# A change to a kernel

A Trainium2 kernel in raw Bass. Each change is traced through the code before it is run; then its result is given, and at the end why.

## The inputs

From the reference program:

~~~python
kernel_name = 'mk_macaron_d1_jaxref_r4_7463c1'
~~~

The reference program's inputs, by name, type and shape:

~~~text
L0_attn_x: float32 [4, 1024, 256]
L0_attn_Wq: float32 [256, 256]
L0_attn_bq: float32 [256]
L0_attn_Wk: float32 [256, 256]
L0_attn_bk: float32 [256]
L0_attn_Wv: float32 [256, 256]
L0_attn_bv: float32 [256]
L0_attn_Wo: float32 [256, 256]
L0_attn_bo: float32 [256]
L0_attn_J_attn: float32 [16, 16, 16]
L0_attn_lambda_attn: float32 []
L0_ffn_Wg: float32 [256, 8]
L0_ffn_W_in: float32 [8, 256, 1024]
L0_ffn_W_out: float32 [8, 512, 256]
~~~

## The kernel

This version passes the check below. Parts that the changes do not touch are left out, as marked.

~~~python
from contextlib import ExitStack
import concourse.bass as bass
from concourse import mybir
F32 = mybir.dt.float32
F32R = mybir.dt.float32r
BF16 = mybir.dt.bfloat16
I32 = mybir.dt.int32
ALU = mybir.AluOpType
ACT = mybir.ActivationFunctionType
AX = mybir.AxisListType
P = 128
BATCH, SEQ, D = 4, 1024, 256
TOK = BATCH * SEQ
NT = TOK // P
KD = D // P
EXP, TOPK, FF = 8, 2, 512
CAP = 1280
ST = CAP // P
KF = FF // P
ROW = D + 1
NOWHERE = 1 << 20
LN_EPS = 1e-5
CHUNKS = [(0, 512), (512, 512), (1024, 256)]
# ... lines 24 to 29 stand in the diff
            self.step_sems[name] = self.sem(name)
        return self.step_sems[name]
    def part(self, eng):
        eng.sem_inc(self.step_sem("parted"), 1)
    def sb(self, name, shape, dt=F32, ctx=None):
# ... lines 35 to 40 stand in the diff
        return [self.sem(f"{prefix}_{n}") for n in names.split()]
def chain(kit, eng, sem):
    def link(ins):
        kit.steps[sem] = kit.steps.get(sem, 0) + 1
        ins.then_inc(kit.step_sem(sem), 1)
        eng.wait_ge(kit.step_sem(sem), kit.steps[sem])
    return link
def constants(kit):
    nc = kit.nc
    c = {
        "ident": kit.sb("ident", [P, P]),
# ... lines 52 to 63 left out
HP = 32
PACK = 6 * HD
KT = SEQ // P
QC = 512
def build_constants(kit, c, x_dram):
    nc = kit.nc
    x_in, = kit.sems("const", "x_in")
    rank_i = kit.sb("rank_i", [P, EXP], I32)
    with nc.Block() as block:
        @block.sync
        def _(sp):
            xv = x_dram.rearrange("(t p) d -> p t d", p=P)
            for q in range(4):
                n = NT // 4
                sp.dma_start(c["x"][:, q * n * D:(q + 1) * n * D].rearrange("p (t d) -> p t d", d=D),
                             xv[:, q * n:(q + 1) * n, :]).then_inc(x_in, 16)
            sp.wait_ge(x_in, 64)
        @block.gpsimd
        def _(pool):
            link = chain(kit, pool, "pool_step")
            for name, v in (("ident", 0.0), ("ident_bf", 0.0), ("before_bf", 1.0), ("ones_bf", 1.0),
                            ("mask", 0.0)):
                link(nc.gpsimd.memset(c[name][:], v))
            for name in ("ident", "ident_bf"):
                link(nc.gpsimd.affine_select(out=c[name][:], in_=c[name][:], compare_op=ALU.not_equal, fill=1.0,
                                             base=0, pattern=[[-1, P]], channel_multiplier=1))
            link(nc.gpsimd.affine_select(out=c["before_bf"][:], in_=c["before_bf"][:], compare_op=ALU.is_ge, fill=0.0,
                                         base=-1, pattern=[[1, P]], channel_multiplier=-1))
            link(nc.gpsimd.affine_select(out=c["mask"][:, QC - P:], in_=c["mask"][:, QC - P:], compare_op=ALU.is_ge,
                                         fill=MASKED, base=0, pattern=[[-1, P]], channel_multiplier=1))
            link(nc.gpsimd.iota(rank_i[:], pattern=[[-1, EXP]], base=EXP, channel_multiplier=0))
            link(nc.gpsimd.tensor_copy(c["rank"][:], rank_i[:]))
def rstd_of(nc, link, mean, rstd, stats, tmp, root_ready, act_ready):
# ... lines 97 to 99 left out
    link(nc.vector.tensor_scalar(mean, mean, 0.5, None, ALU.mult))
    link(nc.vector.tensor_tensor(a, me, mo, ALU.subtract))
    link(nc.vector.tensor_tensor(a, a, a, ALU.mult))
    link(nc.vector.tensor_tensor(b, qe, qo, ALU.add))
    link(nc.vector.tensor_scalar(b, b, 1.0 / D, LN_EPS, ALU.mult, ALU.add))
    nc.vector.scalar_tensor_tensor(ve, a, 0.25, b, ALU.mult, ALU.add).then_inc(root_ready, 1)
    nc.vector.wait_ge(act_ready, 1)
    link(nc.vector.reciprocal(a, rstd))
    link(nc.vector.tensor_tensor(b, a, a, ALU.mult))
# ... lines 109 to 115 stand in the diff
        sb = lambda n, s, dt=F32: kit.sb(f"r{r}_{n}", s, dt, ctx)
        ps = lambda n, s: kit.ps(f"r{r}_{n}", s, ctx)
        wg = sb("wg", [P, KD, EXP])
        blank = sb("blank", [P, ST * ROW])
        stats = sb("stats", [P, NT, 6])
# ... lines 121 to 123 left out
        rows = sb("rows", [P, NT * ROW])
        rows3 = rows[:].rearrange("p (t c) -> p t c", c=ROW)
        xnT = [sb(f"xnT{u}", [P, KD, P]) for u in range(2)]
        logits = sb("logits", [P, NT * EXP])
# ... lines 128 to 132 left out
        cum = sb("cum", [P, TOPK * NT * EXP])
        ahead = sb("ahead", [P, TOPK * NT * EXP])
# ... lines 135 to 137 left out
        dest_i = sb("dest_i", [P, TOPK * NT], I32)
        id_i = sb("id_i", [P, NT], I32)
        den = sb("den", [P, NT])
        tp = [ps(f"tp{u}", [P, KD, P]) for u in range(2)]
        lg_ps = [ps(f"lg{u}", [P, 512]) for u in range(2)]
        within_ps = ps("within", [P, TOPK * NT * EXP])
# ... lines 144 to 157 stand in the diff
                    sp.dma_start(disp[e * CAP:(e + 1) * CAP, :].rearrange("(p j) c -> p (j c)", p=P),
                                 blank[:]).then_inc(filled, 16)
                    n += 1
                if r == 0:
                    zero = blank[:].rearrange("p (j c) -> p j c", c=ROW)[:, 0:8, 0:D]
                    for q in range(TOPK * NT // 8):
                        sp.dma_start(ydram[q * 8 * P:(q + 1) * 8 * P, :].rearrange("(p j) c -> p j c", p=P),
                                     zero).then_inc(filled, 16)
                        n += 1
                sp.wait_ge(filled, 16 * n)
            @block.gpsimd
            def _(pool):
                nc.gpsimd.memset(blank[:], 0.0).then_inc(blank_ready, 1)
                pool.wait_ge(blank_ready, 1)
                nc.gpsimd.memset(blank[:].rearrange("p (j c) -> p j c", c=ROW)[:, :, D].bitcast(I32),
                                 NOWHERE).then_inc(blank_ready, 1)
                nc.gpsimd.iota(id_i[:], pattern=[[P, NT]], base=0, channel_multiplier=1).then_inc(ids_ready, 1)
                pool.wait_ge(routed, 1)
                pool.wait_ge(row_kept, NT + U)
                pool.wait_ge(filled, 16 * (EXP + (8 if r == 0 else 0)))
                for k, sent in enumerate((sent0, sent1)):
                    if k:
                        pool.wait_ge(ids_moved, 1)
                    for t in range(NT):
                        nc.gpsimd.indirect_dma_start(
                            disp, bass.IndirectOffsetOnAxis(ap=dest_i[:, k * NT + t:k * NT + t + 1], axis=0),
                            rows3[:, t, :], None, bounds_check=EXP * CAP - 1, oob_is_err=False).then_inc(sent, 16)
                pool.wait_ge(sent1, 16 * NT)
            @block.vector
            def _(dve):
                link = chain(kit, dve, "dve_step")
                with nc.vector.Fori(0, NT // U) as i:
                    for u in range(U):
                        t = i * U + u
                        nc.vector.bn_stats(stats[:].rearrange("p t s -> p (t s)")[:, bass.ds(t * 6, 6)],
                                           x[:, bass.ds(t * D, D)]).then_inc(stats_done, 1)
                dve.wait_ge(stats_done, NT)
# ... lines 195 to 244 left out
                link(nc.vector.tensor_scalar(dest[:], rk[:], -float(CAP), float(EXP * CAP + NOWHERE), ALU.mult, ALU.add))
                link(nc.vector.tensor_tensor(dest[:], dest[:], slot[:], ALU.add))
                link(nc.vector.scalar_tensor_tensor(dest[:], keep[:], -float(NOWHERE), dest[:], ALU.mult, ALU.add))
                link(nc.vector.tensor_copy(dest_i[:], dest[:].rearrange("p k t -> p (k t)")))
                dve.wait_ge(ids_ready, 1)
                ids = rows3[:, :, D].bitcast(I32)
                nc.vector.tensor_copy(ids, id_i[:]).then_inc(routed, 1)
                link(nc.vector.tensor_tensor(best[:], best[:], keep[:], ALU.mult))
                link(nc.vector.tensor_tensor(den[:], best[:, 0, :], best[:, 1, :], ALU.add))
                link(nc.vector.tensor_scalar(den[:], den[:], 1e-9, None, ALU.max))
                link(nc.vector.reciprocal(den[:], den[:]))
# ... lines 256 to 261 stand in the diff
            def _(act):
                act.wait_ge(root_ready, 1)
                nc.scalar.activation(rstd[:], tmp[2][:], ACT.Sqrt).then_inc(root_done, 1)
                act.sem_inc(logits_done, 2)
                with nc.scalar.Fori(0, NT // U) as i:
                    for u in range(U):
                        t = i * U + u
                        act.wait_ge(tposed, t + 1 + U)
                        act.wait_ge(logits_done, t + 1)
                        nc.scalar.copy(xnT[u % 2][:], tp[u % 2][:]).then_inc(xnT_ready, 1)
# ... lines 272 to 277 stand in the diff
                pe.sem_inc(lg_free, 2)
                pe.sem_inc(xnT_ready, 2)
                def transposes(t, u):
                    pe.wait_ge(normed, t + 1)
                    pe.wait_ge(xnT_ready, t + 1)
                    for k in range(KD):
                        last = nc.tensor.transpose(tp[u % 2][:, k, :], stage[u][:, k * P:(k + 1) * P], c["ident"][:])
                    last.then_inc(tposed, 1)
                def project(t, u):
                    pe.wait_ge(xnT_ready, t + 3)
                    pe.wait_ge(lg_free, t + 1)
                    for k in range(KD):
                        last = nc.tensor.matmul(lg_ps[u % 2][:, 0:EXP], xnT[u % 2][:, k, :], wg[:, k, :],
                                                start=(k == 0), stop=(k == KD - 1))
                    last.then_inc(logits_done, 1)
                with nc.tensor.Fori(0, NT // U) as i:
                    for u in range(U):
                        transposes(i * U + u, u)
                        if u:
                            project(i * U + u - 1, u - 1)
                    project(i * U + U - 1, U - 1)
# ... lines 299 to 313 stand in the diff
        hid = [sb(f"hid{u}", [P, 512]) for u in range(2)]
        h_hi = [sb(f"h_hi{u}", [P, KF, 512], F32R) for u in range(2)]
        h_lo = [sb(f"h_lo{u}", [P, KF, 512], F32R) for u in range(2)]
        res = [sb(f"res{u}", [P, D]) for u in range(4)]
        tp = ps("tp", [P, KD, 512])
        a_ps = [ps(f"a{u}", [P, 512]) for u in range(2)]
# ... lines 320 to 358 stand in the diff
                link = chain(kit, pool, "pool_step")
                for q in range(RB):
# ... lines 361 to 529 stand in the diff
    with ExitStack() as ctx:
        y = [kit.sb(f"c{r}_y{u}", [P, TOPK, U, D], F32, ctx) for u in range(2)]
        mixed, first, stored = kit.sems(f"c{r}", "mixed first stored")
        y_in = kit.sems(f"c{r}_y_in", "0 1")
        with nc.Block() as block:
            @block.sync
            def _(sp):
                yv = ydram.rearrange("(k t p) d -> p k t d", k=TOPK, p=P)
                sp.sem_inc(mixed, 2 * U)
                with nc.sync.Fori(0, NT // U // 2) as i:
                    for u in range(2):
                        s = i * 2 + u
                        sp.wait_ge(mixed, (s + 1) * U)
                        for k in range(TOPK):
                            sp.dma_start(y[u][:, k, :, :], yv[:, k, bass.ds(s * U, U), :]).then_inc(y_in[u], 16)
            @block.vector
            def _(dve):
                with nc.vector.Fori(0, NT // U // 2) as i:
                    for u in range(2):
                        s = i * 2 + u
                        dve.wait_ge(y_in[u], (i + 1) * 16 * TOPK)
                        for k in range(TOPK):
                            if k:
                                dve.wait_ge(first, (s + 1) * U)
                            for v in range(U):
                                t = s * U + v
                                xt = x[:, bass.ds(t * D, D)]
                                nc.vector.scalar_tensor_tensor(
                                    xt, y[u][:, k, v, :], gates[:].rearrange("p k t -> p (k t)")[:, bass.ds(t + k * NT, 1)],
                                    xt, ALU.mult, ALU.add).then_inc(mixed if k else first, 1)
            if out_dram is not None:
                @block.scalar
                def _(act):
                    ov = out_dram.rearrange("(t p) d -> p t d", p=P)
                    with nc.scalar.Fori(0, NT // U) as i:
                        act.wait_ge(mixed, (i + 3) * U)
                        act.dma_start(ov[:, bass.ds(i * U, U), :],
                                      x[:].rearrange("p (t d) -> p t d", d=D)[:, bass.ds(i * U, U), :]).then_inc(stored, 16)
                    act.wait_ge(stored, NT // U * 16)
def project(kit, c, w, packs, v_dram):
    nc, x = kit.nc, c["x"]
    U = QC // P
    with ExitStack() as ctx:
        sb = lambda n, s, dt=F32: kit.sb(f"q_{n}", s, dt, ctx)
# ... lines 574 to 577 left out
        NW = 3 * KD * D
        w_raw = sb("w_raw", [P, NW + KD * P])
        w_hi, w_lo = (sb(n, [P, NW + KD * P], F32R) for n in ("w_hi", "w_lo"))
# ... lines 581 to 589 left out
        tp = ps("tp", [P, KD, QC])
# ... lines 591 to 601 left out
        with nc.Block() as block:
            @block.sync
            def _(sp):
# ... lines 605 to 636 left out
            def _(pool):
                nc.gpsimd.memset(w_raw[:, NW:], 0.0).then_inc(j_zero, 1)
                nc.gpsimd.memset(vals[:], 0.0).then_inc(v_ready, 1)
                pool.wait_ge(v_ready, 1)
                nc.gpsimd.memset(vals[:, :, :, HD:HD + 1], 1.0).then_inc(v_ready, 1)
                with nc.gpsimd.Fori(0, 2 * BATCH) as i:
                    for g in range(KD):
                        for n, (name, hi, lo) in enumerate((("q", Q_HI, Q_LO), ("k", K_HI, K_LO), ("tk", TK_HI, TK_LO))):
                            pool.wait_ge(hi_done, i * 10 + g * 5 + (1, 3, 4)[n])
                            nc.gpsimd.tensor_tensor(pack[g][:, lo, :], full[name][g][:], pack[g][:, hi, :].bitcast(F32),
                                                    ALU.subtract).then_inc(pool_lo, 1)
            @block.vector
            def _(dve):
# ... lines 650 to 695 left out
            def _(act):
# ... lines 697 to 731 left out
                            last = nc.tensor.transpose(tp[:, k, u * P:(u + 1) * P], stage[u][:, k * P:(k + 1) * P], c["ident"][:])
# ... lines 733 to 759 left out
def attend(kit, c, packs, v_dram, o_dram, bo_dram):
# ... lines 761 to 771 left out
    UNITS = [(qt, part) for qt in range(KT) for part in range(1 + (qt >= 4))]
    NU = len(UNITS)
    with ExitStack() as ctx:
        sb = lambda n, s, dt=F32: kit.sb(f"a_{n}", s, dt, ctx)
# ... lines 776 to 788 left out
        o_ps = ps("o", [P, QC])
# ... lines 790 to 808 left out
        with nc.Block() as block:
# ... lines 810 to 860 left out
                def body(i, u, last):
                    g = i * NB + u
                    for s in range(NS):
                        for z, (kt, col, q0, w, lead) in enumerate(on_diagonal(s)):
                            if z == 0:
                                pool.wait_ge(weighed, 2 + g * NS * GH + (s + 1) * GH)
                                kit.part(pool)
                            block_w = wts[(u * NS + s) % 2][:, :, col:col + P]
                            nc.gpsimd.affine_select(out=block_w, in_=block_w, compare_op=ALU.is_ge, fill=0.0, base=0,
                                                    pattern=[[0, GH], [1, P]], channel_multiplier=-1).then_inc(cleared, 1)
# ... lines 871 to 893 left out
                def body(i, u, last):
                    g = i * NB + u
                    for s in range(NS):
                        for j in range(GH):
                            q = s * GH + j
                            if not last:
                                maxima(g + 1, q // 6, (2 * (q % 6), 2 * (q % 6) + 1))
# ... lines 901 to 904 left out
            def _(act):
# ... lines 906 to 917 left out
                def body(i, u, last):
# ... lines 919 to 938 left out
            def _(pe):
# ... lines 940 to 943 left out
                def max_unit(n, ub, h, z):
                    qt, part = UNITS[z]
                    m = n * GH * NU + h * NU + z
                    pe.wait_ge(max_read, m + 1)
                    bank = m_ps[m_b(h, z)]
                    width = (qt + 1) * P - part * QC if part or qt < 4 else QC
                    stream = max(width, 2 * P)
                    last = nc.tensor.matmul(bank[:, 0:stream], qp[ub][0:PACK, h, qt * P:(qt + 1) * P],
# ... lines 952 to 956 left out
                    nc.tensor.transpose(t_ps[0:KT, 0:P], tops[h % 2][:], c["ident"][:]).then_inc(turned, 1)
                def score(g, u, s, j):
# ... lines 959 to 963 left out
                    for kt, col, q0, w, lead in blocks:
                        at = ch * QC + q0
                        last = nc.tensor.matmul(s_ps[q % 2][:, col - lead:col + w], kp[u][:, j, kt * P:(kt + 1) * P],
                                                qp[u][:, j, at - lead:at + w], start=True, stop=True)
                    last.then_inc(scored, 1)
                def mix(g, u, s, blocks, done):
                    ch = STEPS[s][0]
                    for kt, col, q0, w, lead in blocks:
# ... lines 972 to 975 left out
                        for j in range(GH):
                            pe.wait_ge(weighed, 2 + g * NS * GH + s * GH + j + 1)
                            last = nc.tensor.matmul(o_ps[j * HP:(j + 1) * HP, q0:q0 + w], vg[u][:, kt, j, :],
# ... lines 979 to 982 left out
                def body(i, u, last):
# ... lines 984 to 986 left out
                    for s in range(NS):
                        for j in range(GH):
# ... lines 989 to 993 left out
                            if s and j % 2:
                                blocks = STEPS[s - 1][1]
                                cut = (len(blocks) + 1) // 2
                                part = blocks[:cut] if j == 1 else blocks[cut:]
                                if len(blocks) == 1:
                                    part = blocks if j == 3 else []
# ... lines 1000 to 1012 left out
def project_out(kit, c, o_dram, inv_dram, wo_dram):
    nc, x = kit.nc, c["x"]
    U = QC // P
    with ExitStack() as ctx:
# ... lines 1017 to 1025 left out
        with nc.Block() as block:
            @block.sync
            def _(sp):
# ... lines 1029 to 1046 left out
            def _(dve):
# ... lines 1048 to 1068 left out
            def _(pe):
                pe.wait_ge(wo_in, 16)
                pe.sem_inc(y_read, 2)
                with nc.tensor.Fori(0, BATCH) as b:
                    for half in range(2):
                        i = b * 2 + half
                        pe.wait_ge(averaged, i + 1 + 2)
                        for u in range(U):
                            t = i * U + u
                            pe.wait_ge(y_read, t + 1)
                            for k in range(KD):
                                last = nc.tensor.matmul(y_ps[u % 2][:, 0:D], mean[half][:, k, u * P:(u + 1) * P], wo[:, k, :],
                                                        start=(k == 0), stop=(k == KD - 1))
                            last.then_inc(y_done, 1)
def program(nc, x, w, out):
    with ExitStack() as ctx:
        kit = Kit(nc, ctx)
        c = constants(kit)
        gates = kit.sb("gates", [P, TOPK, NT])
        scratch = lambda name, shape: nc.dram_tensor(name, shape, F32, kind="Internal").ap()
        disp = [scratch(f"disp{r}", (EXP * CAP, ROW)) for r in range(2)]
        ydram = scratch("choice_rows", (TOPK * TOK, D))
        spare = scratch("spare", (4, P, 16))
        packs = scratch("packs", (8, BATCH, D, SEQ))
        v_dram = scratch("values", (BATCH * NG, KT, P, GH * HP))
        o_dram = scratch("attended", (BATCH * NG, P, SEQ))
# ... lines 1095 to 1102 stand in the diff
        attend(kit, c, packs, v_dram, o_dram, w["bo"])
        project_out(kit, c, o_dram, inv_dram, w["WoT"])
        mixture(1, out)
_NAMES = ["Wg", "W_in", "W_out", "WqT", "WkT", "WvT", "WoT", "bq", "bk", "bv", "bo", "J", "lam"]
def kernel(**inputs):
    import numpy as np
# ... lines 1109 to 1111 left out
    arrays = {"x": a("L0_attn_x").reshape(TOK, D), "Wg": a("L0_ffn_Wg"), "W_in": a("L0_ffn_W_in"), "W_out": a("L0_ffn_W_out"),
# ... lines 1113 to 1123 left out
~~~

## The check

Each version is built for the chip and then run in the instruction-level simulator with its race detector on. The run must end, and the outputs must be finite and agree with the reference within bounds. A version can fail by a data race, a semaphore race, a deadlock, NaN or inf, wrong values, a read of memory that it has not written, or a refusal by the build. The simulator fills memory that was never written with NaN and refuses most reads of bytes that still belong to an earlier tile. The race detector takes semaphore waits and drains, with what follows from them, as order. Queue order serves between TensorE's matmuls and transposes, except in the row-tile case below; on another engine it does not order a compute instruction's write after an earlier compute instruction's read, whatever the distance. It also counts as data races, when nothing orders them, two engines on one PSUM bank and 32-partition quadrant, reads included; two matmuls from different row tiles of one tiling mode into one bank and quadrant; and two Pool instructions in which different Q7 cores both read or both write the same 16 partitions, the cores being counted from each operand's start partition. A wait on an engine's compute instruction covers its earlier compute instructions. Most reads of SBUF or PSUM bytes last written under another tensor's name are refused, padding included.

## Change 1, to the kernel above

~~~diff
--- before.py
+++ after.py
@@ -24,6 +24,7 @@
 class Kit:
     def __init__(self, nc, ctx):
         self.nc, self.ctx = nc, ctx
+        self.kept = {}
         self.steps, self.step_sems = {}, {}
     def step_sem(self, name):
         if name not in self.step_sems:
@@ -35,6 +36,16 @@
         return (ctx or self.ctx).enter_context(self.nc.sbuf_tensor(name, shape, dt))
     def ps(self, name, shape, ctx=None, dt=F32):
         return (ctx or self.ctx).enter_context(self.nc.psum_tensor(f"{name}_psum", shape, dt))
+    def sems_again(self, prefix, names):
+        if prefix not in self.kept:
+            self.kept[prefix] = self.sems(prefix, names)
+        else:
+            with self.nc.Block() as block:
+                @block.sync
+                def _(sp):
+                    for sem in self.kept[prefix]:
+                        sp.sem_clear(sem)
+        return self.kept[prefix]
     def sem(self, name):
         return self.ctx.enter_context(self.nc.semaphore(name))
     def sems(self, prefix, names):
@@ -109,7 +120,17 @@
     link(nc.vector.tensor_tensor(b, b, ve, ALU.mult))
     link(nc.vector.tensor_scalar(b, b, -0.5, 1.5, ALU.mult, ALU.add))
     link(nc.vector.tensor_tensor(rstd, a, b, ALU.mult))
-def route(kit, c, r, wg_dram, disp, ydram, gates):
+NIN, NOUT = KD * 2 * FF, KF * D
+W_PARTS = [(z * NIN // 2, (z + 1) * NIN // 2) for z in range(2)] + [(NIN, NIN + NOUT)]
+def expert_weights(kit, ctx, r):
+    sb = lambda n, dt=F32: kit.sb(f"e{r}_{n}", [P, NIN + NOUT], dt, ctx)
+    return {"raw": sb("w_raw"), "hi": [sb(f"w_hi{u}", F32R) for u in range(2)], "lo": [sb(f"w_lo{u}", F32R) for u in range(2)]}
+def load_weights(eng, weights, w_in_dram, w_out_dram, e, sem):
+    eng.dma_start(weights["raw"][:, 0:NIN].rearrange("p (k f) -> p k f", k=KD),
+                  w_in_dram.rearrange("e (k p) f -> p (e k) f", p=P)[:, bass.ds(e * KD, KD), :]).then_inc(sem, 16)
+    eng.dma_start(weights["raw"][:, NIN:].rearrange("p (k d) -> p k d", k=KF),
+                  w_out_dram.rearrange("e (k p) d -> p (e k) d", p=P)[:, bass.ds(e * KF, KF), :]).then_inc(sem, 16)
+def route(kit, c, r, wg_dram, w_in_dram, w_out_dram, disp, ydram, gates, weights):
     nc, x = kit.nc, c["x"]
     U = 4
     with ExitStack() as ctx:
@@ -144,14 +165,15 @@
         total_ps = ps("total", [P, TOPK * NT * EXP])
         (wg_in, blank_ready, filled, stats_done, root_ready, root_done, normed, row_kept,
          tposed, xnT_ready, logits_done, lg_free, centred, powered, hot_ready, counted,
-         ids_ready, routed, sent0, ids_moved, sent1) = kit.sems(
-            f"r{r}", "wg_in blank_ready filled stats_done root_ready root_done normed row_kept "
+         ids_ready, routed, sent0, ids_moved, sent1, w_loaded, w_split, w_rest) = kit.sems_again(
+            "route", "wg_in blank_ready filled stats_done root_ready root_done normed row_kept "
             "tposed xnT_ready logits_done lg_free centred powered hot_ready counted "
-            "ids_ready routed sent0 ids_moved sent1")
+            "ids_ready routed sent0 ids_moved sent1 w_loaded w_split w_rest")
         with nc.Block() as block:
             @block.sync
             def _(sp):
                 sp.dma_start(wg[:], wg_dram.rearrange("(k p) e -> p k e", p=P)).then_inc(wg_in, 16)
+                load_weights(nc.sync, weights, w_in_dram, w_out_dram, 0, w_loaded)
                 sp.wait_ge(blank_ready, 2)
                 n = 0
                 for e in range(EXP):
@@ -256,6 +278,9 @@
                 link(nc.vector.tensor_scalar(den[:], den[:], 0.5, None, ALU.mult))
                 for k in range(TOPK):
                     link(nc.vector.tensor_tensor(gates[:, k, :], best[:, k, :], den[:], ALU.mult))
+                dve.wait_ge(w_split, 1)
+                nc.vector.tensor_tensor(weights["lo"][0][:], weights["raw"][:], weights["hi"][0][:].bitcast(F32),
+                                        ALU.subtract).then_inc(w_rest, 1)
                 dve.wait_ge(sent0, 16 * NT)
                 nc.vector.tensor_scalar(ids, ids, TOK, None, ALU.add).then_inc(ids_moved, 1)
             @block.scalar
@@ -272,6 +297,8 @@
                         nc.scalar.copy(rows[:, bass.ds(t * ROW, D)], stage[u][:]).then_inc(row_kept, 1)
                 act.wait_ge(centred, 1)
                 nc.scalar.activation(prob[:], prob[:], ACT.Exp).then_inc(powered, 1)
+                act.wait_ge(w_loaded, 32)
+                nc.scalar.copy(weights["hi"][0][:], weights["raw"][:]).then_inc(w_split, 1)
             @block.tensor
             def _(pe):
                 pe.wait_ge(wg_in, 16)
@@ -299,15 +326,12 @@
                 pe.wait_ge(hot_ready, 1)
                 nc.tensor.matmul(within_ps[:], c["before_bf"][:], hot_bf[:], start=True, stop=True)
                 nc.tensor.matmul(total_ps[:], c["ones_bf"][:], hot_bf[:], start=True, stop=True).then_inc(counted, 1)
-def experts(kit, c, r, w_in_dram, w_out_dram, disp, ydram, spare):
+def experts(kit, c, r, w_in_dram, w_out_dram, disp, ydram, spare, weights):
     nc = kit.nc
     with ExitStack() as ctx:
         sb = lambda n, s, dt=F32: kit.sb(f"e{r}_{n}", s, dt, ctx)
         ps = lambda n, s: kit.ps(f"e{r}_{n}", s, ctx)
-        NIN, NOUT = KD * 2 * FF, KF * D
-        w_raw = sb("w_raw", [P, NIN + NOUT])
-        w_hi = [sb(f"w_hi{u}", [P, NIN + NOUT], F32R) for u in range(2)]
-        w_lo = [sb(f"w_lo{u}", [P, NIN + NOUT], F32R) for u in range(2)]
+        w_raw, w_hi, w_lo = weights["raw"], weights["hi"], weights["lo"]
         slots = [sb(f"slots{u}", [P, ST * ROW]) for u in range(2)]
         s_hi, s_lo = sb("s_hi", [P, KD, CAP], F32R), sb("s_lo", [P, KD, CAP], F32R)
         act_a = [sb(f"act_a{u}", [P, 512]) for u in range(2)]
@@ -320,39 +344,45 @@
         g_ps = [ps(f"g{u}", [P, 512]) for u in range(2)]
         o_ps = [ps(f"o{u}", [P, 512]) for u in range(2)]
         (w_loaded, w_split, w_rest, s_tposed, s_hi_done, s_lo_done, a_done, g_done, gelu_done, hid_done,
-         h_hi_done, h_lo_done, o_done, res_ready, slots_free) = kit.sems(
-            f"e{r}", "w_loaded w_split w_rest s_tposed s_hi_done s_lo_done a_done g_done gelu_done hid_done "
+         h_hi_done, h_lo_done, o_done, res_ready, slots_free) = kit.sems_again(
+            "experts", "w_loaded w_split w_rest s_tposed s_hi_done s_lo_done a_done g_done gelu_done hid_done "
             "h_hi_done h_lo_done o_done res_ready slots_free")
-        slots_in = kit.sems(f"e{r}_slots_in", "0 1")
-        y_sent = kit.sems(f"e{r}_y_sent", "0 1 2 3")
-        NC = len(CHUNKS)
+        slots_in = kit.sems_again("experts_slots_in", "0 1")
+        y_sent = kit.sems_again("experts_y_sent", "0 1 2 3")
+        NC, NW = len(CHUNKS), len(W_PARTS)
         w_in_at = lambda w, k, f: w[:, k * 2 * FF + f * P:k * 2 * FF + (f + 1) * P]
         w_out_at = lambda w, k: w[:, NIN + k * D:NIN + (k + 1) * D]
-        SPLIT0, HID0, O0, RES0, Y0 = 1, 2, 2 * ST, 2, 16
+        HID0, O0, RES0, Y0 = 2, 2 * ST, 2, 16
         RB = len(res)
         sent_in = lambda q, n: len([m for m in range(n) if m % RB == q])
         BODY = 2 * ST
         SENT = sent_in(0, BODY) * 16
         assert all(sent_in(q, BODY) * 16 == SENT for q in range(RB))
         m_ = lambda u, ci, f: (u * NC + ci) * KF + f
+        def in_turn(eng, body):
+            with eng.Fori(0, EXP // 2 - 1) as i:
+                body(i, 0, True)
+                body(i, 1, True)
+            body(EXP // 2 - 1, 0, True)
+            body(EXP // 2 - 1, 1, False)
         with nc.Block() as block:
             @block.sync
             def _(sp):
-                sp.sem_inc(w_rest, SPLIT0)
-                sp.sem_inc(slots_free, 2)
-                w_in_v = w_in_dram.rearrange("e (k p) f -> p (e k) f", p=P)
-                w_out_v = w_out_dram.rearrange("e (k p) d -> p (e k) d", p=P)
+                sp.sem_inc(w_rest, NW)
                 disp_v = disp.rearrange("(q j) c -> q (j c)", j=ST)
-                with nc.sync.Fori(0, EXP // 2) as i:
-                    for u in range(2):
-                        e = i * 2 + u
-                        sp.wait_ge(slots_free, e + 1)
-                        sp.dma_start(slots[u][:], disp_v[bass.ds(e * P, P), :]).then_inc(slots_in[u], 16)
-                        sp.wait_ge(w_rest, e + 1)
-                        sp.dma_start(w_raw[:, 0:NIN].rearrange("p (k f) -> p k f", k=KD),
-                                     w_in_v[:, bass.ds(e * KD, KD), :]).then_inc(w_loaded, 16)
-                        sp.dma_start(w_raw[:, NIN:].rearrange("p (k d) -> p k d", k=KF),
-                                     w_out_v[:, bass.ds(e * KF, KF), :]).then_inc(w_loaded, 16)
+                def load_slots(e, u):
+                    sp.dma_start(slots[u][:], disp_v[bass.ds(e * P, P), :]).then_inc(slots_in[u], 16)
+                def load_next(e, u, first=False):
+                    if not first:
+                        sp.wait_ge(slots_free, e)
+                    load_slots(e, u)
+                    sp.wait_ge(w_rest, e * NW)
+                    load_weights(nc.sync, weights, w_in_dram, w_out_dram, e, w_loaded)
+                load_slots(0, 0)
+                load_next(1, 1, first=True)
+                with nc.sync.Fori(0, EXP // 2 - 1) as i:
+                    load_next(i * 2 + 2, 0)
+                    load_next(i * 2 + 3, 1)
             @block.gpsimd
             def _(pool):
                 last_row = nc.gpsimd.to_reg(TOPK * TOK - 1)
@@ -361,169 +391,197 @@
                     link(nc.gpsimd.memset(res[q][:], 0.0))
                 for q in range(RB):
                     nc.gpsimd.dma_start(spare[q], res[q][:, 0:16]).then_inc(y_sent[q], Y0)
-                with nc.gpsimd.Fori(0, EXP // 2) as i:
-                    for u in range(2):
-                        e = i * 2 + u
-                        def rests(ci):
-                            n = CHUNKS[ci][1]
-                            for f in range(KF):
-                                m = e * NC * KF + ci * KF + f
-                                pool.wait_ge(h_hi_done, m + 1)
-                                hh = h_hi[(u * NC + ci) % 2][:, f, 0:n]
-                                nc.gpsimd.tensor_tensor(h_lo[(u * NC + ci) % 2][:, f, 0:n], hid[m_(u, ci, f) % 2][:, 0:n],
-                                                        hh.bitcast(F32), ALU.subtract).then_inc(h_lo_done, 1)
-                        def send(ci):
-                            c0, n = CHUNKS[ci]
-                            for j in range(c0 // P, (c0 + n) // P):
-                                pool.wait_ge(res_ready, e * ST + j + 1 + RES0)
-                                kit.part(pool)
-                                at = bass.IndirectOffsetOnAxis(
-                                    ap=slots[u][:, j * ROW + D:j * ROW + D + 1].bitcast(I32), axis=0)
-                                nc.gpsimd.indirect_dma_start(ydram, at, res[(u * ST + j) % RB][:], None,
-                                                             bounds_check=last_row,
-                                                             oob_is_err=False).then_inc(y_sent[(u * ST + j) % RB], 16)
-                        pool.wait_ge(w_split, e + 1)
-                        nc.gpsimd.tensor_tensor(w_lo[u][:], w_raw[:], w_hi[u][:].bitcast(F32),
-                                                ALU.subtract).then_inc(w_rest, 1)
-                        rests(0)
-                        rests(1)
-                        send(0)
-                        rests(2)
-                        send(1)
-                        send(2)
-                        for q in range(RB):
-                            pool.wait_ge(y_sent[q], Y0 + i * SENT + sent_in(q, (u + 1) * ST) * 16)
-                        pool.sem_inc(slots_free, 1)
+                def body(i, u, more):
+                    e = i * 2 + u
+                    def rests(ci):
+                        n = CHUNKS[ci][1]
+                        for f in range(KF):
+                            m = e * NC * KF + ci * KF + f
+                            pool.wait_ge(h_hi_done, m + 1)
+                            hh = h_hi[(u * NC + ci) % 2][:, f, 0:n]
+                            nc.gpsimd.tensor_tensor(h_lo[(u * NC + ci) % 2][:, f, 0:n], hid[m_(u, ci, f) % 2][:, 0:n],
+                                                    hh.bitcast(F32), ALU.subtract).then_inc(h_lo_done, 1)
+                    def send(ci):
+                        c0, n = CHUNKS[ci]
+                        for j in range(c0 // P, (c0 + n) // P):
+                            pool.wait_ge(res_ready, e * ST + j + 1 + RES0)
+                            kit.part(pool)
+                            at = bass.IndirectOffsetOnAxis(
+                                ap=slots[u][:, j * ROW + D:j * ROW + D + 1].bitcast(I32), axis=0)
+                            nc.gpsimd.indirect_dma_start(ydram, at, res[(u * ST + j) % RB][:], None,
+                                                         bounds_check=last_row,
+                                                         oob_is_err=False).then_inc(y_sent[(u * ST + j) % RB], 16)
+                    rests(0)
+                    for q in range(RB):
+                        pool.wait_ge(y_sent[q], Y0 + i * SENT + sent_in(q, u * ST) * 16)
+                    pool.sem_inc(slots_free, 1)
+                    rests(1)
+                    send(0)
+                    rests(2)
+                    send(1)
+                    send(2)
+                in_turn(nc.gpsimd, body)
+                for q in range(RB):
+                    pool.wait_ge(y_sent[q], Y0 + EXP // 2 * SENT)
             @block.vector
             def _(dve):
                 dve.sem_inc(o_done, O0)
-                with nc.vector.Fori(0, EXP // 2) as i:
-                    for u in range(2):
-                        e = i * 2 + u
-                        def slots_lo(ci):
-                            c0, n = CHUNKS[ci]
-                            dve.wait_ge(s_hi_done, e * NC + ci + 1)
-                            nc.vector.tensor_tensor(s_lo[:, :, c0:c0 + n], tp[:, :, 0:n],
-                                                    s_hi[:, :, c0:c0 + n].bitcast(F32),
-                                                    ALU.subtract).then_inc(s_lo_done, 1)
-                        def hidden(ci):
-                            n = CHUNKS[ci][1]
-                            h = (u * NC + ci) % 2
-                            c0 = CHUNKS[ci - 2][0] + CHUNKS[ci - 2][1] - (0 if ci >= 2 else CAP)
-                            dve.wait_ge(o_done, e * ST + c0 // P + O0)
-                            for f in range(KF):
-                                m = e * NC * KF + ci * KF + f
-                                q = m_(u, ci, f) % 2
-                                dve.wait_ge(gelu_done, m + 1)
-                                dve.wait_ge(g_done, m + 1)
-                                dve.wait_ge(h_lo_done, m + 1)
-                                nc.vector.tensor_tensor(hid[q][:, 0:n], act_a[q][:, 0:n], g_ps[q][:, 0:n],
-                                                        ALU.mult).then_inc(hid_done, 1)
-                                dve.wait_ge(hid_done, m + 1 + HID0)
-                                nc.vector.tensor_copy(h_hi[h][:, f, 0:n], hid[q][:, 0:n]).then_inc(h_hi_done, 1)
-                        dve.wait_ge(w_loaded, (e + 1) * 32)
-                        dve.wait_ge(o_done, (e - 1) * ST + O0)
-                        nc.vector.tensor_copy(w_hi[u][:], w_raw[:]).then_inc(w_split, 1)
-                        slots_lo(0)
-                        slots_lo(1)
-                        hidden(0)
-                        slots_lo(2)
-                        hidden(1)
-                        hidden(2)
+                def slots_lo(e, ci):
+                    c0, n = CHUNKS[ci]
+                    dve.wait_ge(s_hi_done, e * NC + ci + 1)
+                    nc.vector.tensor_tensor(s_lo[:, :, c0:c0 + n], tp[:, :, 0:n],
+                                            s_hi[:, :, c0:c0 + n].bitcast(F32), ALU.subtract).then_inc(s_lo_done, 1)
+                def body(i, u, more):
+                    e = i * 2 + u
+                    def hidden(ci):
+                        n = CHUNKS[ci][1]
+                        h = (u * NC + ci) % 2
+                        c0 = CHUNKS[ci - 2][0] + CHUNKS[ci - 2][1] - (0 if ci >= 2 else CAP)
+                        dve.wait_ge(o_done, e * ST + c0 // P + O0)
+                        for f in range(KF):
+                            m = e * NC * KF + ci * KF + f
+                            q = m_(u, ci, f) % 2
+                            dve.wait_ge(gelu_done, m + 1)
+                            dve.wait_ge(g_done, m + 1)
+                            dve.wait_ge(h_lo_done, m + 1)
+                            nc.vector.tensor_tensor(hid[q][:, 0:n], act_a[q][:, 0:n], g_ps[q][:, 0:n],
+                                                    ALU.mult).then_inc(hid_done, 1)
+                            dve.wait_ge(hid_done, m + 1 + HID0)
+                            nc.vector.tensor_copy(h_hi[h][:, f, 0:n], hid[q][:, 0:n]).then_inc(h_hi_done, 1)
+                    def weights_rest(z):
+                        a, b = W_PARTS[z]
+                        dve.wait_ge(w_split, e * NW + z + 1)
+                        nc.vector.tensor_tensor(w_lo[1 - u][:, a:b], w_raw[:, a:b], w_hi[1 - u][:, a:b].bitcast(F32),
+                                                ALU.subtract).then_inc(w_rest, 1)
+                    hidden(0)
+                    slots_lo(e, 2)
+                    if more:
+                        weights_rest(0)
+                    hidden(1)
+                    if more:
+                        weights_rest(1)
+                        weights_rest(2)
+                    hidden(2)
+                    if more:
+                        slots_lo(e + 1, 0)
+                        slots_lo(e + 1, 1)
+                slots_lo(0, 0)
+                slots_lo(0, 1)
+                in_turn(nc.vector, body)
             @block.scalar
             def _(act):
                 act.sem_inc(hid_done, HID0)
                 act.sem_inc(h_lo_done, HID0)
-                with nc.scalar.Fori(0, EXP // 2) as i:
-                    for u in range(2):
-                        e = i * 2 + u
-                        def slots_hi(ci):
-                            c0, n = CHUNKS[ci]
-                            act.wait_ge(s_tposed, e * NC + ci + 1)
-                            nc.scalar.copy(s_hi[:, :, c0:c0 + n], tp[:, :, 0:n]).then_inc(s_hi_done, 1)
-                        def gelu(ci):
-                            n = CHUNKS[ci][1]
-                            for f in range(KF):
-                                m = e * NC * KF + ci * KF + f
-                                q = m_(u, ci, f) % 2
-                                act.wait_ge(a_done, m + 1)
-                                act.wait_ge(hid_done, m + 1)
-                                nc.scalar.activation(act_a[q][:, 0:n], a_ps[q][:, 0:n], ACT.Gelu).then_inc(gelu_done, 1)
-                        def results(ci):
-                            c0, n = CHUNKS[ci]
-                            for j in range(c0 // P, (c0 + n) // P):
-                                m = e * ST + j
-                                act.wait_ge(o_done, m + 1 + O0)
-                                b = u * ST + j
-                                act.wait_ge(y_sent[b % RB], Y0 + SENT * i + b // RB * 16)
-                                nc.scalar.copy(res[b % RB][:], o_ps[(u * ST + j) % 2][:, 0:D]).then_inc(res_ready, 1)
-                        slots_hi(0)
-                        slots_hi(1)
-                        gelu(0)
-                        slots_hi(2)
-                        gelu(1)
-                        results(0)
-                        gelu(2)
-                        results(1)
-                        results(2)
+                def slots_hi(e, ci):
+                    c0, n = CHUNKS[ci]
+                    act.wait_ge(s_tposed, e * NC + ci + 1)
+                    nc.scalar.copy(s_hi[:, :, c0:c0 + n], tp[:, :, 0:n]).then_inc(s_hi_done, 1)
+                def body(i, u, more):
+                    e = i * 2 + u
+                    def gelu(ci):
+                        n = CHUNKS[ci][1]
+                        for f in range(KF):
+                            m = e * NC * KF + ci * KF + f
+                            q = m_(u, ci, f) % 2
+                            act.wait_ge(a_done, m + 1)
+                            act.wait_ge(hid_done, m + 1)
+                            nc.scalar.activation(act_a[q][:, 0:n], a_ps[q][:, 0:n], ACT.Gelu).then_inc(gelu_done, 1)
+                    def results(ci):
+                        c0, n = CHUNKS[ci]
+                        for j in range(c0 // P, (c0 + n) // P):
+                            m = e * ST + j
+                            act.wait_ge(o_done, m + 1 + O0)
+                            b = u * ST + j
+                            act.wait_ge(y_sent[b % RB], Y0 + SENT * i + b // RB * 16)
+                            nc.scalar.copy(res[b % RB][:], o_ps[(u * ST + j) % 2][:, 0:D]).then_inc(res_ready, 1)
+                    def weights_high(z):
+                        a, b = W_PARTS[z]
+                        if z == 0:
+                            act.wait_ge(w_loaded, (e + 1) * 32)
+                            act.wait_ge(o_done, e * ST + O0)
+                        nc.scalar.copy(w_hi[1 - u][:, a:b], w_raw[:, a:b]).then_inc(w_split, 1)
+                    gelu(0)
+                    slots_hi(e, 2)
+                    if more:
+                        weights_high(0)
+                    gelu(1)
+                    if more:
+                        weights_high(1)
+                    results(0)
+                    if more:
+                        weights_high(2)
+                    gelu(2)
+                    if more:
+                        slots_hi(e + 1, 0)
+                    results(1)
+                    if more:
+                        slots_hi(e + 1, 1)
+                    results(2)
+                slots_hi(0, 0)
+                slots_hi(0, 1)
+                in_turn(nc.scalar, body)
             @block.tensor
             def _(pe):
                 pe.sem_inc(s_lo_done, 1)
                 pe.sem_inc(res_ready, RES0)
-                with nc.tensor.Fori(0, EXP // 2) as i:
-                    for u in range(2):
-                        e = i * 2 + u
-                        def transposes(ci):
-                            c0, n = CHUNKS[ci]
-                            if ci == 0:
-                                pe.wait_ge(slots_in[u], (i + 1) * 16)
-                            pe.wait_ge(s_lo_done, e * NC + ci + 1)
-                            for j in range(n // P):
-                                for k in range(KD):
-                                    at = (c0 // P + j) * ROW + k * P
-                                    last = nc.tensor.transpose(tp[:, k, j * P:(j + 1) * P], slots[u][:, at:at + P],
-                                                               c["ident"][:])
-                            last.then_inc(s_tposed, 1)
-                        def up(ci):
-                            c0, n = CHUNKS[ci]
-                            pe.wait_ge(s_lo_done, e * NC + ci + 2)
-                            if ci == 0:
-                                pe.wait_ge(w_rest, e + 1 + SPLIT0)
-                            for f in range(KF):
-                                m = e * NC * KF + ci * KF + f
-                                q = m_(u, ci, f) % 2
-                                pe.wait_ge(hid_done, m + 1)
-                                for half, bank, done in ((0, a_ps, a_done), (KF, g_ps, g_done)):
-                                    terms = [(w, s, k) for k in range(KD)
-                                             for w, s in ((w_hi[u], s_hi), (w_hi[u], s_lo), (w_lo[u], s_hi))]
-                                    for z, (w, s, k) in enumerate(terms):
-                                        last = nc.tensor.matmul(bank[q][:, 0:n], w_in_at(w, k, half + f),
-                                                                s[:, k, c0:c0 + n], start=(z == 0),
-                                                                stop=(z == len(terms) - 1))
-                                    last.then_inc(done, 1)
-                        def down(ci):
-                            c0, n = CHUNKS[ci]
-                            h = (u * NC + ci) % 2
-                            pe.wait_ge(h_lo_done, e * NC * KF + (ci + 1) * KF + HID0)
-                            for j in range(n // P):
-                                m = e * ST + c0 // P + j
-                                pe.wait_ge(res_ready, m + 1)
-                                terms = [(w, s, k) for k in range(KF)
-                                         for w, s in ((w_hi[u], h_hi[h]), (w_lo[u], h_hi[h]), (w_hi[u], h_lo[h]))]
+                def transposes(e, u, tile, ci):
+                    c0, n = CHUNKS[ci]
+                    if ci == 0:
+                        pe.wait_ge(slots_in[u], (tile + 1) * 16)
+                    pe.wait_ge(s_lo_done, e * NC + ci + 1)
+                    for j in range(n // P):
+                        for k in range(KD):
+                            at = (c0 // P + j) * ROW + k * P
+                            last = nc.tensor.transpose(tp[:, k, j * P:(j + 1) * P], slots[u][:, at:at + P], c["ident"][:])
+                    last.then_inc(s_tposed, 1)
+                def body(i, u, more):
+                    e = i * 2 + u
+                    def up(ci):
+                        c0, n = CHUNKS[ci]
+                        pe.wait_ge(s_lo_done, e * NC + ci + 2)
+                        if ci == 0:
+                            pe.wait_ge(w_rest, (e + 1) * NW)
+                        for f in range(KF):
+                            m = e * NC * KF + ci * KF + f
+                            q = m_(u, ci, f) % 2
+                            pe.wait_ge(hid_done, m + 1)
+                            for half, bank, done in ((0, a_ps, a_done), (KF, g_ps, g_done)):
+                                terms = [(w, s, k) for k in range(KD)
+                                         for w, s in ((w_hi[u], s_hi), (w_hi[u], s_lo), (w_lo[u], s_hi))]
                                 for z, (w, s, k) in enumerate(terms):
-                                    last = nc.tensor.matmul(o_ps[(u * ST + c0 // P + j) % 2][:, 0:D],
-                                                            s[:, k, j * P:(j + 1) * P], w_out_at(w, k),
-                                                            start=(z == 0), stop=(z == len(terms) - 1))
-                                last.then_inc(o_done, 1)
-                        transposes(0)
-                        transposes(1)
-                        up(0)
-                        transposes(2)
-                        up(1)
-                        down(0)
-                        up(2)
-                        down(1)
-                        down(2)
+                                    last = nc.tensor.matmul(bank[q][:, 0:n], w_in_at(w, k, half + f),
+                                                            s[:, k, c0:c0 + n], start=(z == 0),
+                                                            stop=(z == len(terms) - 1))
+                                last.then_inc(done, 1)
+                    def down(ci):
+                        c0, n = CHUNKS[ci]
+                        h = (u * NC + ci) % 2
+                        pe.wait_ge(h_lo_done, e * NC * KF + (ci + 1) * KF + HID0)
+                        for j in range(n // P):
+                            m = e * ST + c0 // P + j
+                            pe.wait_ge(res_ready, m + 1)
+                            terms = [(w, s, k) for k in range(KF)
+                                     for w, s in ((w_hi[u], h_hi[h]), (w_lo[u], h_hi[h]), (w_hi[u], h_lo[h]))]
+                            for z, (w, s, k) in enumerate(terms):
+                                last = nc.tensor.matmul(o_ps[(u * ST + c0 // P + j) % 2][:, 0:D],
+                                                        s[:, k, j * P:(j + 1) * P], w_out_at(w, k),
+                                                        start=(z == 0), stop=(z == len(terms) - 1))
+                            last.then_inc(o_done, 1)
+                    next_tile = i + u
+                    up(0)
+                    transposes(e, u, i, 2)
+                    up(1)
+                    down(0)
+                    up(2)
+                    if more:
+                        transposes(e + 1, 1 - u, next_tile, 0)
+                    down(1)
+                    if more:
+                        transposes(e + 1, 1 - u, next_tile, 1)
+                    down(2)
+                transposes(0, 0, 0, 0)
+                transposes(0, 0, 0, 1)
+                in_turn(nc.tensor, body)
 def combine(kit, c, r, ydram, gates, out_dram):
     nc, x = kit.nc, c["x"]
     U = 4
@@ -1095,8 +1153,10 @@
         inv_dram = scratch("inverse_sums", (P, QC))
         build_constants(kit, c, x)
         def mixture(r, to):
-            route(kit, c, r, w["Wg"], disp[r], ydram, gates)
-            experts(kit, c, r, w["W_in"], w["W_out"], disp[r], ydram, spare)
+            with ExitStack() as both:
+                weights = expert_weights(kit, both, r)
+                route(kit, c, r, w["Wg"], w["W_in"], w["W_out"], disp[r], ydram, gates, weights)
+                experts(kit, c, r, w["W_in"], w["W_out"], disp[r], ydram, spare, weights)
             combine(kit, c, r, ydram, gates, to)
         mixture(0, None)
         project(kit, c, w, packs, v_dram)
~~~

### Trace

1. The hunks, in order.
 - Kit gains `kept` and `sems_again`. The first call makes semaphores. A later call with the same prefix clears them on sync inside a Block of its own.
 - `expert_weights` allocates raw, hi[2] and lo[2]. `load_weights` issues two DMAs, +32 in total. `route` takes the weights and uses the reused semaphores, plus w_loaded, w_split, w_rest.
 - In route, sync loads expert 0, DVE writes lo[0] and ACT writes hi[0].
 - `experts` takes the weights from outside, and `in_turn` runs three loop trips plus two static bodies.
 - Sync, Pool, DVE, ACT and PE are reordered. The hi split moves to ACT and the lo split to DVE, in three parts. The next expert's transposes run in the current body.
 - `mixture` wraps route and experts in one stack.

2. Names and space. Each weight tensor is (2048+1024)*4 = 12288 B, five of them 61440 B. In route they now sit beside x (32768 B), rows (32896 B), blank (10280 B) and small tensors; many sizes are in left-out lines, so no full total can be formed. Experts already held the weights with slots 20560, s_hi/s_lo 20480, h_* 32768 and about 12 KB more. The visible route tensors are smaller than that. The stack closes before `combine` allocates. PSUM is unchanged: 2+2+2+2 = 8 banks.

3. Operands. `nc.scalar.copy(weights["hi"][0][:], ...)` is fp32 in SBUF to F32R; the copy into s_hi already goes to F32R, from PSUM. DVE `tensor_tensor` reads raw and hi viewed as F32, all in SBUF from partition 0, so no quadrant mismatch. Neither touches PSUM.

4. Route. Who writes raw before ACT reads it? Sync's two DMAs; `act.wait_ge(w_loaded, 32)` needs the full 32. DVE waits w_split 1. Is lo[0] finished before experts? Its w_rest has no waiter, but the later `ids_moved` increment on DVE is awaited by Pool, and that wait covers earlier DVE work. Could DVE's new wait hold up the route? ACT reaches the split after `powered`, which depends on nothing DVE does after w_split. No loop of waits.

5. Clears. Are any DMA increments still in flight when round 1 clears? wg_in is awaited by PE, filled by sync, sent0 by DVE, sent1 by Pool, route's w_loaded by ACT. In experts: w_loaded ends at 7*32 = 224, and body 6 waits (6+1)*32 = 224. slots_in ends at 64 each; PE waits (3+1)*16 for tile 3 of both. y_sent ends at 16+4*80 = 336, awaited by Pool after `in_turn`. The clears come after several whole Blocks, and later increments after the clearing Block ends. Tensor addresses are already reused across those same Block ends, so order there is what this kernel is built on. The step semaphores keep their running counts and are not cleared.

6. Sync in experts. `sem_inc(w_rest, 3)`, slots 0, slots 1, wait w_rest 3, weights 1 into raw. Raw's route readers are in an earlier Block. For e=2: slots_free 2, slots[0], w_rest 6, weights. The 6 is 3 plus DVE's three parts of body 0, so both ACT (through w_split) and DVE have read raw. For e=7: slots_free 7, w_rest 21 = 3+6*3. Can DVE's increments stand in for the preset? They need w_loaded, which follows the preset on sync. Single meaning.

7. slots reuse. Pool adds one to slots_free in body e after `rests(0)` and the y_sent waits. Load e=2 overwrites slots[0]: needs body 1, where u=1 waits 16+sent_in(q,10)*16 = 64,64,48,48. Those are all sends of expert 0. PE's transposes of expert 0 precede up(0) of expert 1, which h_hi_done implies. Load e=3 needs body 2, waiting 96 on each: all twenty sends. Closed by `pool.wait_ge(y_sent[q], ...)`.

8. Weight buffers. Body e writes w_hi[1-u] for expert e+1, last read by PE for e-1. `act.wait_ge(o_done, e * ST + O0)`: at e=1 this is 30, meaning ten downs of expert 0. At e=0 it is 20, the preset; PE's possible ten cannot reach it alone, and more need w_rest 6 from this very split. At e=6, 80. DVE writes w_lo after w_split, so it inherits that. DVE's old read of w_hi is ordered through w_rest, PE, o_done. PE waits `(e + 1) * NW`: 3, 6, ..., 24; the last is 3+7*3 = 24, since seven bodies have `more`.

9. Early transposes and tp. T(e+1,0) waits s_lo_done 3(e+1)+1, with preset 1: chunk 2 of e has been read by DVE, and DVE came after ACT by s_hi_done. T(e+1,1) waits for lo of (e+1,0). Tile indexes: u=0 uses slots_in[1], (i+1)*16; u=1 uses slots_in[0], (i+2)*16. At i=2,u=1 this is 64, load e=6. Correct.
 Is s_hi overwritten while up still reads it? ACT waits s_tposed of T(e+1,0), issued after up(2); the wait on that transpose covers the earlier matmuls. The same path orders s_lo. Chunk 2 of e follows up(2) of e-1 on PE too.

10. Deadlock, body e in the middle. PE: up0, T2, up1, down0, up2, T0', down1, T1', down2. ACT: gelu0, hi2, wh0, gelu1, wh1, results0, wh2, gelu2, hi0', results1, hi1', results2. DVE: hidden0, lo2, rest0, hidden1, rest1, rest2, hidden2, lo0', lo1'.
 - wh0 waits w_loaded, so slots_free e+1, so Pool's rests(0) and e-1's sends. These need gelu0, hidden0 and results2 of e-1, all earlier. At e=0 sync loads without it.
 - rest2 waits wh2, after results0, which needs down0, which needs chunk 0's h_lo and res_ready, from ACT's own results0. down0 does not need hidden2.
 - up2 needs hidden1's hid_done, then hidden2, which needs o_done of down0 (20+4) and gelu2.
 - hi0' needs T0', placed before down1; T0' needs lo2 and slots e+1. down1 needs results1, after hi0'. T1' needs lo0', after hidden2; hidden2 needs Pool's rests(2), after send(0), which needs results0 only.
 - results2 at j=8 needs the send of j=4: send(1), after rests(2) and results1. No cycle. The last body drops the next-expert work on PE, ACT and DVE alike.

11. res, hid, h_* and o_ps. y_sent for b=10 is 16+80i+32: sends 2 and 6 of res[2]. hid_done, h_lo_done and res_ready counts keep their formulas; hidden(0) still waits for down chunk 1 of e-1. Static e=6,7 give the same arithmetic with i=3. The a, g and o banks keep their handshakes.

12. Weighing. No fault stands out. The riskiest new access is ACT overwriting w_hi[1-u] inside the current body, closed by `act.wait_ge(o_done, e * ST + O0)`. The residual risk is the clear of reused semaphores, whose order rests on Block ends, and unprinted route lines. The forecast is a pass.

Verdict before the run: it passes the check (chance of passing: 85 in 100).

### Result

The version failed with a semaphore race.

~~~text
SemaphoreRace: Pool (I-9220) drains, which waits for semaphore $120 route_sent0 to reach 1024, the software DGE's count for the DMAs it queued on it, but the semaphore is at 512 after being decremented or cleared without a dma_reset: on hardware Pool is still waiting (dma_reset the semaphore before clearing it).
~~~

## Trying a fix

Pool drains while the software DGE's count for `route_sent0` is 1024 and the semaphore holds 512. NT is 32, so `route` queues 32 indirect DMAs of 16 on `sent0`: 512 per round. `sems_again`, added by the change, lets round 1 reuse round 0's semaphore after `sp.sem_clear(sem)`. The clear takes the semaphore to 0 but leaves the queued count at 512, so round 1 ends at 512 against 1024. Step 5 weighs only increments in flight. A semaphore for Pool-issued DMAs must keep its count or be fresh. A fresh one per round needs no reset, whose call is printed nowhere. `sent1` and the four `y_sent` have the same slip. `wg_in`, `filled`, `w_loaded` and `slots_in` count sync-issued DMAs and stay shared.

~~~diff
--- before.py
+++ after.py
@@ -166,8 +166,9 @@
         (wg_in, blank_ready, filled, stats_done, root_ready, root_done, normed, row_kept,
          tposed, xnT_ready, logits_done, lg_free, centred, powered, hot_ready, counted,
-         ids_ready, routed, sent0, ids_moved, sent1, w_loaded, w_split, w_rest) = kit.sems_again(
+         ids_ready, routed, ids_moved, w_loaded, w_split, w_rest) = kit.sems_again(
             "route", "wg_in blank_ready filled stats_done root_ready root_done normed row_kept "
             "tposed xnT_ready logits_done lg_free centred powered hot_ready counted "
-            "ids_ready routed sent0 ids_moved sent1 w_loaded w_split w_rest")
+            "ids_ready routed ids_moved w_loaded w_split w_rest")
+        sent0, sent1 = kit.sems(f"r{r}", "sent0 sent1")
         with nc.Block() as block:
             @block.sync
@@ -349,5 +350,5 @@
             "h_hi_done h_lo_done o_done res_ready slots_free")
         slots_in = kit.sems_again("experts_slots_in", "0 1")
-        y_sent = kit.sems_again("experts_y_sent", "0 1 2 3")
+        y_sent = kit.sems(f"e{r}_y_sent", "0 1 2 3")
         NC, NW = len(CHUNKS), len(W_PARTS)
         w_in_at = lambda w, k, f: w[:, k * 2 * FF + f * P:k * 2 * FF + (f + 1) * P]
~~~

Each round's `sent0`, `sent1` and `y_sent` now start unused and are never cleared, so queued counts and semaphores agree at 512 and 336. The two functions take 51 semaphores over both rounds, against 84 before the change, so the total stays below that of the passing kernel. Waits and data order are unchanged. The remaining risk is a fault in round 1's `experts`, which the stopped run may not have reached, including its clears; a pass is likely. Chance of passing: 88 in 100.

The patched version passed the check.

The pass bears out the cause; the `sent1` and `y_sent` hunks were not tested alone, and nothing was run on a chip. The patch cures the fault, giving up reuse of six semaphores. Two phrases need correction. In "must keep its count or be fresh", a `dma_reset` before the clear is, by the message, a third way. "Step 5 weighs only increments in flight" is false: it also orders the clears by Block ends.

## Why change 1 failed

The rule comes from the message: the software DGE keeps its own count of the DMAs queued on a semaphore, and a clear or a decrement without a reset does not lower it. A settled value is therefore not enough.

Before the change, `kit.sems(f"r{r}", ...)` and `kit.sems(f"e{r}_y_sent", ...)` gave each round its own semaphores, never cleared.

That a chip would hang rests on the message.

The trace in hindsight. Step 5 went wrong. It asked "Are any DMA increments still in flight when round 1 clears?", answered with final values and added an order by Block ends. It assumed that a semaphore whose value is settled can be cleared whoever increments it, and did not separate the semaphores by the engine that issues the DMA.

The printed code shows the split: `sp.sem_clear(sem)` runs over all names of `"route"` and `"experts_y_sent"`, among them `sent0`, `sent1` and `y_sent`, whose DMAs are issued from `nc.gpsimd`. No reset precedes the clear in `sems_again`. That the software DGE holds a separate count, which a clear does not lower and which a Pool drain waits for the semaphore to reach, is what to know beforehand; the numbers follow from `NT` and the two calls of `mixture`.

Step 12's "No fault stands out" is false and follows from step 5. It named the clear as residual risk but tied it to Block ends, which is not the cause. Step 5's final values for `slots_in` and `y_sent` do hold, and the patched version keeps both.

To carry over. When a change reuses a semaphore by clearing or decrementing it, list which engine's DMAs increment it: one that Pool's software DGE DMAs increment needs a `dma_reset` first, even if every DMA has landed. Otherwise leave its count running, with waits that allow for it, or take a fresh semaphore per round.
